# A change to a kernel

A Trainium2 kernel in Tile for eight cores. Each change is traced through the code before it is run; then its result is given, and at the end why.

## The inputs

From the reference program:

~~~python
kernel_name = 'mk_seq_preln_d1_jaxref_r8_9670b2'
~~~

The reference program's inputs, by name, type and shape, before any split over the cores:

~~~text
L0_attn_x: bfloat16 [16, 256, 128]
L0_attn_Wq: bfloat16 [128, 128]
L0_attn_Wk: bfloat16 [128, 128]
L0_attn_Wv: bfloat16 [128, 128]
L0_attn_Wo: bfloat16 [128, 128]
L0_ffn_Wqkv: bfloat16 [6, 128, 3072]
L0_ffn_q_scale: bfloat16 [6, 64]
L0_ffn_k_scale: bfloat16 [6, 64]
L0_ffn_Wo: bfloat16 [6, 1024, 128]
L0_ffn_ln_g: bfloat16 [6, 128]
L0_ffn_ln_b: bfloat16 [6, 128]
L0_ffn_W1: bfloat16 [6, 128, 682]
L0_ffn_b1: bfloat16 [6, 682]
L0_ffn_W2: bfloat16 [6, 341, 128]
L0_ffn_b2: bfloat16 [6, 128]
~~~

## The kernel

This version passes the check below.

~~~python
import contextlib
import math
import ml_dtypes
import numpy as np
from concourse import bass, mybir
from concourse.alu_op_type import AluOpType as Alu
F32 = mybir.dt.float32
BF = mybir.dt.bfloat16
Act = mybir.ActivationFunctionType
AX = mybir.AxisListType
DEPTH = 6
NEG = -1.0e30
def input_shard_spec():
    return {"L0_attn_x": (("core_a", "core_b", "hbm"), None, None)}
def _consts():
    cols = {}
    parts = []
    def add(name, arr):
        a = np.zeros((128, arr.shape[1]), np.float32)
        a[: arr.shape[0]] = arr
        o = sum(p.shape[1] for p in parts)
        cols[name] = (o, arr.shape[1])
        parts.append(a)
    add("ident", np.eye(128))
    add("ones", np.full((128, 128), 1.0 / 128))
    add("center", np.eye(128) - 1.0 / 128)
    p = np.arange(128)
    add("tri", np.where(p[None, :] > p[:, None], NEG, 0))
    E4 = np.zeros((128, 2, 32))
    for which in range(2):
        for half in range(2):
            E4[half * 64:(half + 1) * 64, which, 2 * half + which] = 1
    add("E", E4.reshape(128, 64))
    pm = np.zeros((128, 128))
    pm[p, p ^ 32] = 1
    add("perm", pm)
    m = np.zeros((128, 2, 4, 2, 32), np.float32)
    a = p % 32
    b = np.arange(32)
    m[:, :, :, 0, :] = np.where(b[None, :] < a[:, None], NEG, 0)[:, None, None]
    m[:, :, :, 1, :] = np.where(b[None, :] > a[:, None], NEG, 0)[:, None, None]
    m[:32, 0, :, 0, :] = NEG
    add("lmask", m.reshape(128, 512))
    return np.concatenate(parts, 1).astype(ml_dtypes.bfloat16), cols
def _rope():
    half = np.arange(0, 64, 2, dtype=np.float64)
    inv = 1.0 / 10000.0 ** (half / 64)
    t = np.arange(256, dtype=np.float64)
    fr = t[:, None] * inv[None, :]
    base = (half + 0.4 * 64) / (1.4 * 64)
    power = (t - 128) / 16
    sc = base[None, :] ** power[:, None]
    cos, sin = np.cos(fr), np.sin(fr)
    out = np.zeros((128, 4, 256), np.float32)
    for which in range(2):
        s = sc if which == 0 else 1.0 / sc
        C = np.concatenate([cos * s, cos * s], 1).T
        S = np.concatenate([sin * s, -sin * s], 1).T
        out[:64, 2 * which] = C
        out[64:, 2 * which] = C
        out[:64, 2 * which + 1] = S
        out[64:, 2 * which + 1] = S
    kb = np.full((128, 1), 0.5 * math.log(LNS), np.float32)
    for c in range(4):
        kb[[32 * c, 32 * c + 2]] += math.log(8.0)
    return np.concatenate([out.reshape(128, 1024), kb], 1)
def kernel(tc, ins, outs):
    with contextlib.ExitStack() as es:
        _Kernel(tc, ins, outs, es).run()
CH = [(0, 128), (128, 256), (341, 469), (469, 597), (256, 341), (597, 682)]
LNS = 65536.0
class _Kernel:
    def __init__(self, tc, ins, outs, es):
        self.tc, self.nc, self.ins, self.out = tc, tc.nc, ins, outs[0]
        self.cst = es.enter_context(tc.sbuf_pool(name="cst", bufs=1))
        self.wp = es.enter_context(tc.sbuf_pool(name="wp", bufs=2))
        self.dr = es.enter_context(tc.tile_pool(name="dr", bufs=2, space=bass.MemoryType.DRAM))
        self.ps = es.enter_context(tc.psum_pool(name="ps", bufs=3))
        self.wk = es.enter_context(tc.sbuf_pool(name="wk", bufs=2))
        self.W = {}
        self.cur = 0
        self.last_tab = None
        self.at = [(-1, 0), (-1, 0)]
        self.ready = 0
    def bank(self, tag, name, dt=F32):
        bufs = BANKS[tag]
        return self.ps.tile([128, 512 if dt == F32 else 1024], dt, name="%s_%d" % (name, self.cur), tag="ps_" + tag, bufs=bufs)
    def tab_op(self, ins):
        if self.last_tab is not None:
            self.tc.add_manual_dep(ins.ins, self.last_tab.ins.name, mybir.DependencyInfo(
                mybir.DependencyClass.NoSync, mybir.DependencyReason.DATA), reason="table order")
        self.last_tab = ins
        return ins
    def act(self, *a, **k):
        return self.tab_op(self.nc.scalar.activation(*a, **k))
    def C(self, name, rows=128):
        o, n = self.cc[name]
        return self.cb[:rows, o:o + n]
    def eng(self, e):
        return {"v": self.nc.vector, "p": self.nc.gpsimd, "s": self.nc.scalar}[e]
    def copy(self, e, dst, src):
        if e == "s":
            self.nc.scalar.copy(dst, src)
        else:
            self.eng(e).tensor_copy(dst, src)
    def queue(self, e):
        return {"y": self.nc.sync, "p": self.nc.gpsimd, "s": self.nc.scalar}[e]
    def pc(self, i, l):
        return self.pcol[:, i, l:l + 1]
    def setup(self):
        nc, ins, cst = self.nc, self.ins, self.cst
        cb_np, self.cc = _consts()
        cdram = nc.inline_tensor(cb_np, name="cbf")
        rdram = nc.inline_tensor(_rope(), name="rope")
        self.tab_op(nc.scalar.preload_act_table_set("natural_log_exp_and_others"))
        self.xrow = cst.tile([128, 2, 2, 128], BF, name="xrow")
        self.cb = cst.tile([128, cb_np.shape[1]], BF, name="cb")
        self.w0 = cst.tile([128, 4, 128], BF, name="w0")
        nc.sync.dma_start(self.xrow[:, 0], ins["L0_attn_x"][0, :, :].rearrange("(p i) d -> p i d", i=2))
        nc.scalar.dma_start(self.cb[:, 0:512], cdram[:, 0:512])
        for i, n in enumerate(["Wq", "Wk", "Wv", "Wo"]):
            (nc.sync if i % 2 else nc.scalar).dma_start(self.w0[:, i, :], ins["L0_attn_" + n][:, :])
        nc.sync.dma_start(self.xrow[:, 1], ins["L0_attn_x"][1, :, :].rearrange("(p i) d -> p i d", i=2))
        nc.sync.dma_start(self.cb[:, 512:], cdram[:, 512:])
        prow = cst.tile([6, 64 + 64 + 128 + 128 + 682 + 128], BF, name="prow")
        off = 0
        poff = {}
        for key, src, n in (("qs", "L0_ffn_q_scale", 64), ("ks", "L0_ffn_k_scale", 64), ("g", "L0_ffn_ln_g", 128),
                            ("b", "L0_ffn_ln_b", 128), ("b1", "L0_ffn_b1", 682), ("b2", "L0_ffn_b2", 128)):
            poff[key] = off
            nc.gpsimd.dma_start(prow[:, off:off + n], ins[src][:, :])
            off += n
        self.prow, self.poff = prow, poff
        rope = cst.tile([128, 1025], F32, name="rope")
        self.rope = rope[:, 0:1024].rearrange("p (a b c) -> p a b c", a=2, b=2)
        self.kb = rope[:, 1024:1025]
        self.load_layer(0)
        nc.sync.dma_start(rope[:], rdram[:, :])
        self.load_layer(1)
        self.epsb = cst.tile([128, 1], F32, name="epsb")
        nc.vector.memset(self.epsb[:], 1e-5)
        self.xs = {}
        for b in range(2):
            for k in range(2):
                t = cst.tile([128, 256], BF, name="xs%d%d" % (b, k))
                nc.vector.memset(t[64:128, 0:1], 0.0)
                self.xs[b, k] = t
        self.x1 = [cst.tile([128, 256], F32, name="x1_%d" % b) for b in range(2)]
        self.sres = [cst.tile([128, 256], F32, name="sres%d" % b) for b in range(2)]
        self.mine = [cst.tile([128, 256], BF, name="mine%d" % b) for b in range(2)]
        self.w0T = cst.tile([128, 4, 128], BF, name="w0T")
        self.w0p = cst.tile([128, 2, 16, 32], BF, name="w0p")
        nc.vector.memset(self.w0p[:], 0.0)
    def params(self):
        nc = self.nc
        pst = self.bank("s", "pst")
        self.pcol = self.cst.tile([128, 11, 6], F32, name="pcol")
        self.lnb = self.cst.tile([128, 6], BF, name="lnb")
        specs = [(i, h, k, 0, 64) for i, k in enumerate(("qs", "ks")) for h in (0, 64)]
        specs += [(2, 0, "g", 0, 128), (3, 0, "b", 0, 128), (4, 0, "b2", 0, 128)]
        specs += [(5 + i, 0, "b1", a, b) for i, (a, b) in enumerate(CH)]
        for i, o, k, a, b in specs:
            nc.tensor.matmul(pst[o:o + b - a, i * 6:i * 6 + 6], self.prow[:, self.poff[k] + a:self.poff[k] + b],
                             self.ident[:6, :6], start=True, stop=True)
        nc.vector.tensor_copy(self.pcol[:, 0:9, :], pst[:, 0:54].rearrange("p (a b) -> p a b", b=6))
        nc.vector.tensor_copy(self.pcol[:85, 9:11, :], pst[:85, 54:66].rearrange("p (a b) -> p a b", b=6))
        nc.vector.tensor_copy(self.lnb[:], self.pcol[:, 3, :])
    def load_layer(self, l):
        if l >= DEPTH:
            return
        nc, wp, ins = self.nc, self.wp, self.ins
        q = self.queue(PLACE["wq"] if l > 1 else "y")
        w = {}
        w["qkv"] = wp.tile([128, 3072], BF, name="qkv")
        q.dma_start(w["qkv"][:], ins["L0_ffn_Wqkv"][l, :, :])
        w["o"] = wp.tile([128, 8, 128], BF, name="wo")
        src = ins["L0_ffn_Wo"][l, :, :].rearrange("(g j d) n -> j d g n", g=4, j=4)
        for j in range(4):
            half, k = j // 2, j % 2
            q.dma_start(w["o"][half * 64:half * 64 + 64, k * 4:k * 4 + 4, :], src[j])
        w["1"] = wp.tile([128, 682], BF, name="w1")
        q.dma_start(w["1"][:], ins["L0_ffn_W1"][l, :, :])
        w["2"] = wp.tile([128, 3, 128], BF, name="w2")
        q.dma_start(w["2"][:, 0:2, :], ins["L0_ffn_W2"][l, 0:256, :].rearrange("(c p) n -> p c n", p=128))
        q.dma_start(w["2"][:85, 2, :], ins["L0_ffn_W2"][l, 256:341, :])
        self.W[l] = w
    def prep_layer(self, l, eng):
        if l >= DEPTH:
            return
        self.ready = l + 1
        nc, wp, w = self.nc, self.wp, self.W[l]
        w["tab"] = wp.tile([128, 2, 2, 256], BF, name="tab", bufs=2)
        for i in (1, 0):
            eng.tensor_scalar(w["tab"][:, i], self.rope[:, i], self.pc(i, l), None, Alu.mult)
        w["1g"] = wp.tile([128, 682], BF, name="w1g", bufs=2)
        eng.tensor_scalar(w["1g"][:], w["1"][:], self.pc(2, l), None, Alu.mult)
        pb = self.bank("s", "pb")
        for i, (a, b) in enumerate(CH):
            nc.tensor.matmul(pb[:b - a, i:i + 1], w["1"][:, a:b], self.lnb[:, l:l + 1], start=True, stop=True)
        w["bias"] = wp.tile([128, 6], F32, name="bias")
        nc.vector.tensor_tensor(w["bias"][:, 0:4], pb[:, 0:4], self.pcol[:, 5:9, l], Alu.add)
        nc.vector.tensor_tensor(w["bias"][:85, 4:6], pb[:85, 4:6], self.pcol[:85, 9:11, l], Alu.add)
    def ahead(self):
        n = len(self.W)
        if n < DEPTH and min(self.at) >= (n - 2, len(STEPS) - 1) and self.at[0] >= (n - 1, AHEAD[0]):
            self.load_layer(n)
        n = self.ready
        if 2 <= n < len(self.W) and self.at[0] >= (n - 1, AHEAD[1]):
            self.prep_layer(n, self.eng(PLACE["prep"][2]))
    def layernorm(self, b, src_b, src_sub, out_dt):
        nc, wk = self.nc, self.wk
        pm = self.bank("u", "pm")
        if out_dt == BF:
            nc.tensor.matmul(pm[:, 0:256], self.center, src_b, start=True, stop=True)
            xc = pm[:, 0:256]
        else:
            nc.tensor.matmul(pm[:, 0:256], self.ones, src_b, start=True, stop=True)
            xc = wk.tile([128, 256], out_dt, name="xc%d" % b, bufs=1)
            nc.vector.tensor_tensor(xc[:], src_sub, pm[:, 0:256], Alu.subtract)
        sq = wk.tile([128, 256], BF, name="lnsq%d" % b)
        if out_dt == BF or PLACE["lnsq"][0] == "s":
            nc.scalar.activation(sq[:], xc[:], Act.Square)
        else:
            nc.vector.tensor_tensor(sq[:], xc[:], xc[:], Alu.mult)
        nc.tensor.matmul(pm[:, 256:512], self.ones, sq[:], start=True, stop=True)
        ve = wk.tile([128, 256], F32, name="ve%d" % b, bufs=1)
        self.act(ve[:], pm[:, 256:512], Act.Ln, bias=self.epsb[:])
        rs = wk.tile([128, 256], out_dt, name="rs%s%d" % ("f" if out_dt == F32 else "b", b), bufs=1)
        self.act(rs[:], ve[:], Act.Exp, scale=-0.5)
        return xc, rs
    def shift(self, b, k):
        nc, xs, s = self.nc, self.xs[b, k], self.sres[b]
        self.copy(PLACE["shift"][2 * k], xs[0:64, :], s[0:64, :])
        self.copy(PLACE["shift"][2 * k + 1], xs[64:128, 1:256], s[64:128, 0:255])
        return xs
    def w0_prep(self):
        nc = self.nc
        pw = self.bank("s", "pw", BF)
        for i in range(4):
            nc.tensor.transpose(pw[:, i * 128:(i + 1) * 128], self.w0[:, i, :], self.ident)
        nc.vector.tensor_copy(self.w0T[:], pw[:, 0:512].rearrange("p (a b) -> p a b", a=4))
        nc.vector.tensor_copy(self.w0p[:, :, :, 0:8], self.w0T[:, 0:2, :].rearrange("p a (h d) -> p a h d", d=8))
    def first(self, b):
        nc, wk, ident = self.nc, self.wk, self.ident
        pxt = self.bank("s", "pxt", BF)
        for i in range(2):
            nc.tensor.transpose(pxt[:, i * 128:(i + 1) * 128], self.xrow[:, b, i, :], ident)
        x0 = wk.tile([128, 256], F32, name="x0_%d" % b, bufs=1)
        xb0 = wk.tile([128, 256], BF, name="xb0_%d" % b, bufs=1)
        pv_ = pxt[:, 0:256].rearrange("p (i q) -> p q i", i=2)
        nc.vector.tensor_copy(xb0[:].rearrange("p (q i) -> p q i", i=2), pv_)
        nc.scalar.copy(x0[:].rearrange("p (q i) -> p q i", i=2), pv_)
        yield 1.0
        xc, rs = self.layernorm(b, xb0[:], x0[:], BF)
        xn = wk.tile([128, 256], BF, name="xn0_%d" % b, bufs=1)
        nc.vector.tensor_tensor(xn[:], xc[:], rs[:], Alu.mult)
        yield 1.5
        if b == 0:
            self.w0_prep()
        qkT = wk.tile([128, 2, 4, 256], BF, name="qkT%d" % b, bufs=1, tag="kt%d" % b)
        for g2 in range(2):
            for which in range(2):
                pq = self.bank("u", "pq")
                for k in range(2):
                    g = g2 * 2 + k
                    nc.tensor.matmul(pq[:, k * 256:(k + 1) * 256],
                                     self.w0p[:, which, 4 * g:4 * g + 4, :].rearrange("p a b -> p (a b)"), xn[:],
                                     start=True, stop=True)
                dst = qkT[:, which, 2 * g2:2 * g2 + 2, :].rearrange("p a b -> p (a b)")
                f = 1.0 if which else 1.0 / math.sqrt(8.0)
                if PLACE["qk0"][2 * g2 + which] == "s":
                    nc.scalar.activation(dst, pq[:], Act.Copy, scale=f)
                else:
                    nc.vector.tensor_scalar(dst, pq[:], f, None, Alu.mult)
            yield L0["proj"]
        v9 = wk.tile([128, 2, 16, 9], BF, name="v9_%d" % b, bufs=1)
        nc.gpsimd.memset(v9[:], 1.0)
        pvv = self.bank("u", "pvv")
        for t in range(2):
            nc.tensor.matmul(pvv[:, t * 128:(t + 1) * 128], xn[:, t * 128:(t + 1) * 128], self.w0T[:, 2, :],
                             start=True, stop=True)
        nc.vector.tensor_copy(v9[:, :, :, 0:8], pvv[:, 0:256].rearrange("p (t h d) -> p t h d", t=2, d=8))
        yield 0.5
        po = self.bank("o", "po0")
        nmx = wk.tile([128, 16, 3], F32, name="nmx%d" % b, bufs=1)
        nm1 = wk.tile([128, 16], F32, name="nm1_%d" % b, bufs=1)
        S, P = {}, {}
        def scores(h):
            s = S[h] = self.bank(L0["s"], "s0")
            g, j = h // 4, h % 4
            r = slice(32 * j, 32 * j + 8)
            tri2 = self.C("tri").unsqueeze(1).to_broadcast([128, 2, 128])
            nc.tensor.matmul(s[:, 0:512].rearrange("p (a b) -> p a b", b=256)[:, :, 0:128], self.ident, tri2, start=True,
                             stop=False, skip_group_check=True)
            nc.tensor.matmul(s[:, 0:128], qkT[r, 0, g, 0:128], qkT[r, 1, g, 0:128], start=False, stop=False,
                             skip_group_check=True)
            nc.tensor.matmul(s[:, 128:384], qkT[r, 0, g, 128:256], qkT[r, 1, g, 0:256], start=False, stop=True,
                             skip_group_check=True)
            nc.vector.tensor_reduce(nmx[:, h, :], s[:, 0:384].rearrange("p (a b) -> p a b", a=3), AX.X, Alu.max,
                                    negate=True)
            self.eng(PLACE["nm1"][h]).tensor_tensor(nm1[:, h:h + 1], nmx[:, h, 1:2], nmx[:, h, 2:3], Alu.min)
        def soft(h):
            if h % 2 == 0:
                P[h // 2] = wk.tile([128, 1024], BF, name="P0_%d" % b, tag="P%d" % b)[:, 0:768].rearrange("p (a b) -> p a b", a=2)
            p = P[h // 2]
            s = S.pop(h)
            self.act(p[:, h % 2, 0:128], s[:, 0:128], Act.Exp, bias=nmx[:, h, 0:1])
            self.act(p[:, h % 2, 128:384], s[:, 128:384], Act.Exp, bias=nm1[:, h:h + 1])
        def pv(hp):
            p = P.pop(hp)
            ptp = self.bank("s", "ptp", BF)
            for i in range(6):
                nc.tensor.transpose(ptp[:, i * 128:(i + 1) * 128], p[:, i // 3, (i % 3) * 128:(i % 3 + 1) * 128],
                                    ident)
            pt = wk.tile([128, 1280], BF, name="pt0_%d" % b, tag="PT%d" % b)[:, 0:768].rearrange("p (a b) -> p a b", a=2)
            dst = pt.rearrange("p a b -> p (a b)")
            self.copy(PLACE["pt0"][hp], dst, ptp[:, 0:768])
            for k in range(2):
                h = 2 * hp + k
                o0 = po[:, h * 9:h * 9 + 9]
                o1 = po[:, 144 + h * 9:144 + h * 9 + 9]
                nc.tensor.matmul(o0, pt[:, k, 0:128], v9[:, 0, h, :], start=True, stop=True)
                nc.tensor.matmul(o1, pt[:, k, 128:256], v9[:, 0, h, :], start=True, stop=False)
                nc.tensor.matmul(o1, pt[:, k, 256:384], v9[:, 1, h, :], start=False, stop=True)
        d1, d2 = L0["lag"]
        for h in range(16 + d2):
            if h < 16:
                scores(h)
            if d1 <= h < 16 + d1:
                soft(h - d1)
            if h >= d2 and (h - d2) % 2 == 0 and h - d2 < 16:
                pv((h - d2) // 2)
            yield L0["head"]
        aT = wk.tile([128, 256], BF, name="aT%d" % b, bufs=1)
        pat = self.bank("s", "pat", BF)
        rd = wk.tile([128, 2, 16], F32, name="rd0_%d" % b, bufs=1)
        pov = po[:, 0:288].rearrange("p (t h d) -> p t h d", t=2, d=9)
        nc.vector.reciprocal(rd[:], pov[:, :, :, 8])
        ar = wk.tile([128, 2, 16, 8], BF, name="ar0_%d" % b, bufs=1)
        for t in range(2):
            nc.vector.tensor_tensor(ar[:, t], pov[:, t, :, 0:8], rd[:, t].unsqueeze(2).to_broadcast([128, 16, 8]),
                                    Alu.mult)
            nc.tensor.transpose(pat[:, t * 128:(t + 1) * 128], ar[:, t].rearrange("p h d -> p (h d)"), ident)
        nc.vector.tensor_copy(aT[:], pat[:, 0:256])
        yield 1.0
        py0 = self.bank("s", "py0")
        nc.tensor.matmul(py0[:, 0:256], self.w0T[:, 3, :], aT[:], start=True, stop=True)
        x1 = self.x1[b]
        nc.vector.tensor_tensor(x1[:], x0[:], py0[:, 0:256], Alu.add)
        nc.vector.tensor_copy(xb0[:], x1[:])
        yield 1.0
        xc, rs = self.layernorm(b, xb0[:], x1[:], F32)
        nc.vector.tensor_tensor(self.sres[b][:], xc[:], rs[:], Alu.mult)
        yield 1.0
    def layer(self, b, l):
        nc, wk, ident, w = self.nc, self.wk, self.ident, self.W[l]
        qkv, tab = w["qkv"], w["tab"]
        xs = self.shift(b, 0)
        yield 0.5
        kt = wk.tile([128, 8, 256], BF, name="kt%d" % b, bufs=1, tag="kt%d" % b)
        qt = wk.tile([128, 8, 256], BF, name="qt%d" % b, bufs=1)
        raws, sqs, rbs = {}, {}, {}
        def raw(which, c2):
            gp = c2 // 2
            if gp not in sqs:
                sqs[gp] = wk.tile([128, 2, 4, 256], BF, name="sq%d" % b, bufs=1)
            p = self.bank("u", "pA")
            for k in range(2):
                base = 1024 * which + (2 * c2 + k) * 128
                nc.tensor.matmul(p[:, k * 256:(k + 1) * 256], qkv[:, base:base + 128], xs[:], start=True, stop=True)
            a = raws[which, c2] = wk.tile([128, 2, 256], BF, name="a%d" % b, bufs=8)
            self.copy(PLACE["a"][2 * c2 + which], a[:].rearrange("p a b -> p (a b)"), p[:])
            sq = sqs[gp][:, which, 2 * (c2 % 2):2 * (c2 % 2) + 2, :]
            e = PLACE["sq"][2 * c2 + which]
            if e == "s":
                nc.scalar.activation(sq.rearrange("p a b -> p (a b)"), p[:], Act.Square)
            else:
                self.eng(e).tensor_tensor(sq, a[:], a[:], Alu.mult)
        def rr(gp):
            sq = sqs.pop(gp)
            pss = self.bank("u", "pss")
            for which in range(2):
                for c4 in range(4):
                    nc.tensor.matmul(pss[32 * c4:32 * c4 + 32, 0:256], self.C("E")[:, which * 32:which * 32 + 32],
                                     sq[:, which, c4, :], start=(which == 0), stop=(which == 1), skip_group_check=True)
            ss = wk.tile([128, 256], F32, name="ss%d" % b)
            nc.vector.tensor_scalar(ss[:], pss[:, 0:256], 1e-24, None, Alu.max)
            ln = wk.tile([128, 256], F32, name="lnss%d" % b)
            self.act(ln[:], ss[:], Act.Ln, scale=LNS)
            r = wk.tile([128, 256], BF, name="r%d" % b)
            self.act(r[:], ln[:], Act.Exp, scale=-0.5, bias=self.kb[:, 0:1])
            rd = self.dr.tile([128, 256], BF, name="rd%d" % b)
            self.queue(PLACE["rq"][0]).dma_start(rd[:], r[:])
            rb = rbs[gp] = wk.tile([128, 4, 2, 256], BF, name="rb%d" % b, bufs=2)
            rv = rd[:].rearrange("(c x w) t -> x c (w t)", x=16, w=2)
            for hh in range(2):
                self.queue(PLACE["rq"][1 + hh]).dma_start(rb[64 * hh:64 * hh + 64].rearrange("p c w t -> p c (w t)"),
                                  rv[hh].unsqueeze(0).to_broadcast([64, 4, 512]))
        def rot(which, c2):
            a = raws.pop((which, c2))
            o = 2 * (c2 % 2)
            rb = rbs[c2 // 2][:, o:o + 2, which, :]
            mode = PLACE["rot"][2 * c2 + which]
            if mode != "o":
                ar = wk.tile([128, 2, 256], BF, name="ar%d" % b, bufs=2)
                self.eng(mode).tensor_tensor(ar[:], a[:], rb, Alu.mult)
                a = ar
            u = wk.tile([128, 2, 2, 256], BF, name="u%d" % b, bufs=3)
            self.eng(PLACE["u"][2 * c2 + which]).tensor_tensor(u[:], a[:].unsqueeze(1).to_broadcast([128, 2, 2, 256]),
                                    tab[:, which].unsqueeze(2).to_broadcast([128, 2, 2, 256]), Alu.mult)
            p = self.bank("u", "pR")
            nc.tensor.matmul(p[:], ident, u[:, 0].rearrange("p a b -> p (a b)"), start=True, stop=False)
            nc.tensor.matmul(p[:], self.C("perm"), u[:, 1].rearrange("p a b -> p (a b)"), start=False, stop=True)
            dst = (qt if which == 0 else kt)[:, 2 * c2:2 * c2 + 2, :]
            if mode != "o":
                nc.scalar.copy(dst.rearrange("p a b -> p (a b)"), p[:])
            else:
                nc.vector.tensor_tensor(dst, rb, p[:].rearrange("p (a b) -> p a b", a=2), Alu.mult)
        v4 = wk.tile([128, 8, 256], BF, name="v4_%d" % b, bufs=1)
        wv = qkv[:, 2048:3072].rearrange("p (g j d) -> p j g d", g=4, j=4)
        def values(w2):
            pv = self.bank("u", "pv4")
            for wi in range(2):
                for j in range(4):
                    wd = 2 * w2 + wi
                    nc.tensor.matmul(pv[32 * j:32 * j + 32, wi * 256:wi * 256 + 256],
                                     xs[:, 32 * wd:32 * wd + 32], wv[:, j], start=True, stop=True)
            self.copy(PLACE["v4"][w2], v4[:, 2 * w2:2 * w2 + 2, :].rearrange("p a b -> p (a b)"), pv[:])
        Ps, Pns, PTs, Ss = {}, {}, {}, {}
        def s1(gp, half):
            pS = self.bank("s", "pS")
            nc.tensor.matmul(pS[:], ident, self.C("lmask"), start=True, stop=False, skip_group_check=True)
            hp = slice(64 * half, 64 * half + 64)
            for wd in range(8):
                t, gq = wd // 4, wd % 4
                for c4 in range(4):
                    c = 4 * gp + c4
                    col = (t * 4 + c4) * 64
                    o = slice(32 * gq, 32 * gq + 32)
                    lo = 32 if wd == 0 else 0
                    nc.tensor.matmul(pS[o, col + lo:col + 64], qt[hp, c, 32 * wd:32 * wd + 32],
                                     kt[hp, c, 32 * wd - 32 + lo:32 * wd + 32], start=False, stop=False,
                                     skip_group_check=True)
            nm = wk.tile([128, 8], BF, name="nm%d" % b)
            nc.vector.tensor_reduce(nm[:], pS[:].rearrange("p (a b) -> p a b", b=64), AX.X, Alu.max, negate=True)
            Ss[gp, half] = pS, nm
        def s2(gp, half):
            pS, nm = Ss.pop((gp, half))
            if half == 0:
                Ps[gp] = wk.tile([128, 1024], BF, name="P%d" % b, tag="P%d" % b)[:].rearrange("p (x a h b) -> p x a h b", x=2, a=8, h=2)
            P = Ps[gp]
            nc.tensor.matmul(pS[:], ident, nm[:].unsqueeze(2).to_broadcast([128, 8, 64]), start=False, stop=True,
                             skip_group_check=True)
            self.act(P[:, :, :, half, :].rearrange("p x a b -> p a x b"),
                     pS[:].rearrange("p (a x b) -> p a x b", a=8, x=2), Act.Exp)
        def norm(gp, half):
            eng = self.eng(PLACE["pn"][2 * gp + half])
            P = Ps[gp]
            if half == 0:
                Pns[gp] = wk.tile([128, 2, 8, 2, 32], BF, name="Pn%d" % b)
            den = wk.tile([128, 8], F32, name="den%d" % b)
            nc.vector.tensor_reduce(den[:], P[:, :, :, half, :].rearrange("p x a b -> p a x b"), AX.XY, Alu.add)
            rden = wk.tile([128, 8], F32, name="rden%d" % b)
            nc.vector.reciprocal(rden[:], den[:])
            eng.tensor_tensor(Pns[gp][:, :, :, half, :].rearrange("p x a b -> p a x b"),
                              P[:, :, :, half, :].rearrange("p x a b -> p a x b"),
                              rden[:].unsqueeze(2).unsqueeze(3).to_broadcast([128, 8, 2, 32]), Alu.mult)
        def trans(gp):
            Pn = Pns.pop(gp)
            pT = self.bank("s", "pT", BF)
            PT = wk.tile([128, 1280], BF, name="PT%d" % b, tag="PT%d" % b)
            for x_ in range(2):
                for t in range(2):
                    for gh in range(2):
                        a = (t * 2 + gh) * 2
                        o = gh * 512 + (1 - x_) * 256 + t * 128
                        nc.tensor.transpose(pT[:, o:o + 128], Pn[:, x_, a:a + 2, :, :].rearrange("p a h b -> p (a h b)"),
                                            ident)
            for k in range(2):
                self.copy(PLACE["pt"][2 * gp + k], PT[:, 512 * k:512 * k + 512], pT[:, 512 * k:512 * k + 512]) if PLACE["pt"][2 * gp] != PLACE["pt"][2 * gp + 1] else None
            if PLACE["pt"][2 * gp] == PLACE["pt"][2 * gp + 1]:
                self.copy(PLACE["pt"][2 * gp], PT[:, 0:1024], pT[:])
            PTs[gp] = PT
        OT = wk.tile([128, 2, 4, 256], BF, name="OT%d" % b, bufs=1)
        def pvs(gp):
            PT = PTs.pop(gp)
            pO = [self.bank("o", "pO%d" % k) for k in range(2)]
            for gh in range(2):
                g = 2 * gp + gh
                for wd in range(8):
                    for j in range(4):
                        r = slice(32 * j, 32 * j + 32)
                        st = v4[r, wd, g * 64:g * 64 + 64]
                        po = pO[j % 2][64 * (j // 2):64 * (j // 2) + 64, gh * 256:(gh + 1) * 256]
                        base = gh * 512 + 32 * wd
                        if wd == 7:
                            mv = PT[r, base:base + 32]
                            o_ = po[:, 32 * wd:32 * wd + 32]
                        else:
                            mv = PT[r, base:base + 576].rearrange("p (a k) -> p a k", k=288)[:, :, 0:32]
                            o_ = po[:, 32 * wd:32 * wd + 64].rearrange("p (a k) -> p a k", a=2)
                        nc.tensor.matmul(o_, st, mv, start=(wd == 0 and gh == 0), stop=(wd == 7),
                                         skip_group_check=True)
            for k in range(2):
                self.copy(PLACE["ot"][2 * gp + k], OT[:, k, 2 * gp:2 * gp + 2, :].rearrange("p a b -> p (a b)"), pO[k][:])
        sres = self.sres[b]
        def proj():
            py = self.bank("u", "py")
            for i in range(4):
                nc.tensor.matmul(py[:, 0:256], w["o"][:, (i // 2) * 4 + i % 2, :], OT[:, i // 2, i % 2, :], start=(i == 0), stop=False)
            for i in range(4):
                nc.tensor.matmul(py[:, 0:256], w["o"][:, (i // 2) * 4 + 2 + i % 2, :], OT[:, i // 2, 2 + i % 2, :], start=False, stop=(i == 3))
            nc.vector.tensor_tensor(sres[:], sres[:], py[:, 0:256], Alu.add)
        box = {}
        def ln():
            x2 = self.shift(b, 1)
            xc, rs = self.layernorm(b, x2[:], x2[:], BF)
            xn = wk.tile([128, 256], BF, name="xn%d" % b, bufs=1)
            nc.vector.tensor_tensor(xn[:], xc[:], rs[:], Alu.mult)
            box["xn"] = xn
        def ffn1():
            xn = box["xn"]
            hid = wk.tile([128, 3, 256], BF, name="hid%d" % b, bufs=1)
            pags, ges = [], []
            for i, (ia, ig) in enumerate(((0, 2), (1, 3), (4, 5))):
                (a0, a1), (g0, g1) = CH[ia], CH[ig]
                n = a1 - a0
                pag = self.bank("u", "pag")
                nc.tensor.matmul(pag[:n, 256:512], w["1g"][:, g0:g1], xn[:], start=True, stop=True)
                nc.tensor.matmul(pag[:n, 0:256], w["1g"][:, a0:a1], xn[:], start=True, stop=True)
                ge = wk.tile([128, 256], BF, name="ge%d" % b, bufs=3)
                self.act(ge[:n], pag[:n, 256:512], Act.Gelu, bias=w["bias"][:n, ig:ig + 1])
                nc.vector.scalar_tensor_tensor(hid[:n, i, :], pag[:n, 0:256], w["bias"][:n, ia:ia + 1], ge[:n], Alu.add,
                                               Alu.mult)
            self.tab_op(nc.scalar.preload_act_table_set("natural_log_exp_and_others"))
            box["hid"] = hid
        def ffn2():
            hid = box["hid"]
            pf = self.bank("u", "pf")
            for i, n in enumerate((128, 128, 85)):
                nc.tensor.matmul(pf[:, 0:256], w["2"][:n, i, :], hid[:n, i, :], start=(i == 0), stop=(i == 2))
            nc.vector.scalar_tensor_tensor(sres[:], pf[:, 0:256], self.pc(4, l), sres[:], Alu.add, Alu.add)
        do = {"raw": raw, "rr": rr, "val": values, "rot": rot, "s1": s1, "s2": s2, "norm": norm, "trans": trans, "pvs": pvs,
              "proj": proj, "ln": ln, "ffn1": ffn1, "ffn2": ffn2}
        for i, (name, *args, cost) in enumerate(STEPS):
            do[name](*args)
            self.at[b] = (l, i)
            self.ahead()
            yield cost
    def last(self, b):
        nc, wk = self.nc, self.wk
        fin = wk.tile([128, 2, 128], BF, name="fin%d" % b, bufs=1)
        tv = lambda t: t[:].rearrange("p (q i) -> p i q", i=2)
        nc.vector.tensor_tensor(fin[:], tv(self.x1[b]), tv(self.sres[b]), Alu.add)
        pfin = self.bank("s", "pfin", BF)
        for i in range(2):
            nc.tensor.transpose(pfin[:, i * 128:(i + 1) * 128], fin[:, i, :], self.ident)
        nc.vector.tensor_copy(self.mine[b][:], pfin[:, 0:256])
        self.gather(b)
        yield 1.0
    def stream(self, b):
        yield from self.first(b)
        for l in range(DEPTH):
            yield from self.layer(b, l)
        yield from self.last(b)
    def run(self):
        nc, tc = self.nc, self.tc
        self.setup()
        self.ident, self.ones, self.center = self.C("ident"), self.C("ones"), self.C("center")
        def extra(g):
            first = True
            n = 0
            for c in g:
                yield c
                n += 1
                if n == L0["prep"][0]:
                    self.params()
                if n == L0["prep"][1]:
                    self.prep_layer(0, self.eng(PLACE["prep"][0]))
                if n == L0["prep"][2]:
                    self.prep_layer(1, self.eng(PLACE["prep"][1]))
        streams = [extra(self.stream(0)), self.stream(1)]
        t = [0.0, OFFSET]
        while streams[0] is not None or streams[1] is not None:
            b = min((i for i in range(2) if streams[i] is not None), key=lambda i: t[i])
            try:
                self.cur = b
                t[b] += next(streams[b])
            except StopIteration:
                streams[b] = None
    def gather(self, b):
        nc, tc = self.nc, self.tc
        every = self.cst.tile([128, 8, 256], BF, name="every%d" % b)
        with tc.collective(replica_groups=[list(range(8))], shared_outs=[every[:]], sems=1) as col:
            (recv,) = col.sems
            col.remote_dma_broadcast_einops(every[:], self.mine[b][:], remote_sem=recv, repeat="R p f -> S p R f")
            col.wait_inc(recv, 16, acquire=[every[:]])
        nc.sync.dma_start(self.out[:, :, :].rearrange("(r s) (p i) d -> s p r (i d)", s=2, i=2)[b], every[:])
OFFSET = 15.0
L0 = {'proj': 1.0, 'head': 1.2, 'lag': [2, 4], 's': 'u', 'prep': [13, 14, 20]}
AHEAD = [12, 20]
BANKS = {'u': 3, 's': 2, 'o': 2}
PLACE = {'a': 'sssssvss',
 'lnsq': 'vs',
 'nm1': 'vvvvvvvvvvvvvvvv',
 'ot': 'sssv',
 'pn': 'pppv',
 'prep': 'vpp',
 'pt': 'ssvs',
 'pt0': 'vvvvvvvv',
 'qk0': 'svsv',
 'rot': 'oooooopo',
 'rq': 'yyy',
 'shift': 'svvs',
 'sq': 'vpsvsvsv',
 'u': 'vpvvvvpp',
 'v4': 'vsss',
 'wq': 'y'}
STEPS = [('raw', 1, 1, 1.2), ('raw', 1, 0, 1.2), ('raw', 0, 0, 1.2), ('raw', 0, 1, 1.2), ('rr', 0, 0.0),
 ('raw', 1, 2, 1.2), ('raw', 0, 2, 1.2), ('raw', 1, 3, 0.7), ('val', 0, 1.3), ('raw', 0, 3, 1.2),
 ('rr', 1, 0.0), ('rot', 1, 1, 1.2), ('rot', 1, 0, 1.2), ('rot', 0, 0, 1.2), ('val', 1, 0.8),
 ('rot', 0, 1, 1.2), ('s1', 0, 0, 0.0), ('rot', 1, 2, 1.2), ('rot', 0, 2, 1.2), ('s1', 0, 1, 0.0),
 ('s2', 0, 0, 0.0), ('s2', 0, 1, 0.0), ('norm', 0, 0, 0.0), ('rot', 1, 3, 1.2), ('rot', 0, 3, 1.2),
 ('norm', 0, 1, 0.0), ('s1', 1, 1, 0.0), ('val', 3, 1.0), ('s1', 1, 0, 0.0), ('s2', 1, 0, 0.0),
 ('val', 2, 1.0), ('trans', 0, 0.8), ('s2', 1, 1, 0.0), ('norm', 1, 0, 2.0), ('pvs', 0, 1.0),
 ('norm', 1, 1, 1.0), ('trans', 1, 1.0), ('pvs', 1, 1.0), ('proj', 1.0), ('ln', 1.0), ('ffn1', 1.5),
 ('ffn2', 1.0)]
~~~

## The check

Each version is built for the chip and then run in the instruction-level simulator with its race detector on. The run must end, and the outputs must be finite and agree with the reference within bounds. A version can fail by a data race, a semaphore race, a deadlock, NaN or inf, wrong values, a read of memory that it has not written, or a refusal by the build. The simulator fills memory that was never written with NaN and refuses most reads of bytes that still belong to an earlier tile. Tile gives a tile its slot at its first write; tiles of one tag take their slots in the order in which the code first writes them, while other ready work may be reordered; a deadlock over slots is found when the kernel is built.

## Change 1, to the kernel above

~~~diff
--- before.py
+++ after.py
@@ -63,7 +63,10 @@
     kb = np.full((128, 1), 0.5 * math.log(LNS), np.float32)
     for c in range(4):
         kb[[32 * c, 32 * c + 2]] += math.log(8.0)
-    return np.concatenate([out.reshape(128, 1024), kb], 1)
+    cap = np.full((128, 1), 1e12, np.float32)
+    for c in range(4):
+        cap[[32 * c, 32 * c + 2]] *= 8.0
+    return np.concatenate([out.reshape(128, 1024), kb, cap], 1).astype(np.float32)
 def kernel(tc, ins, outs):
     with contextlib.ExitStack() as es:
         _Kernel(tc, ins, outs, es).run()
@@ -131,9 +134,9 @@
             nc.gpsimd.dma_start(prow[:, off:off + n], ins[src][:, :])
             off += n
         self.prow, self.poff = prow, poff
-        rope = cst.tile([128, 1025], F32, name="rope")
+        rope = cst.tile([128, 1026], F32, name="rope")
         self.rope = rope[:, 0:1024].rearrange("p (a b c) -> p a b c", a=2, b=2)
-        self.kb = rope[:, 1024:1025]
+        self.kb = rope[:, 1024:1026]
         self.load_layer(0)
         nc.sync.dma_start(rope[:], rdram[:, :])
         self.load_layer(1)
@@ -209,7 +212,7 @@
             self.prep_layer(n, self.eng(PLACE["prep"][2]))
     def layernorm(self, b, src_b, src_sub, out_dt):
         nc, wk = self.nc, self.wk
-        pm = self.bank("u", "pm")
+        pm = self.bank(TAG["pm"], "pm")
         if out_dt == BF:
             nc.tensor.matmul(pm[:, 0:256], self.center, src_b, start=True, stop=True)
             xc = pm[:, 0:256]
@@ -260,7 +263,7 @@
         qkT = wk.tile([128, 2, 4, 256], BF, name="qkT%d" % b, bufs=1, tag="kt%d" % b)
         for g2 in range(2):
             for which in range(2):
-                pq = self.bank("u", "pq")
+                pq = self.bank(TAG["pq"], "pq")
                 for k in range(2):
                     g = g2 * 2 + k
                     nc.tensor.matmul(pq[:, k * 256:(k + 1) * 256],
@@ -275,7 +278,7 @@
             yield L0["proj"]
         v9 = wk.tile([128, 2, 16, 9], BF, name="v9_%d" % b, bufs=1)
         nc.gpsimd.memset(v9[:], 1.0)
-        pvv = self.bank("u", "pvv")
+        pvv = self.bank(TAG["pvv"], "pvv")
         for t in range(2):
             nc.tensor.matmul(pvv[:, t * 128:(t + 1) * 128], xn[:, t * 128:(t + 1) * 128], self.w0T[:, 2, :],
                              start=True, stop=True)
@@ -286,7 +289,7 @@
         nm1 = wk.tile([128, 16], F32, name="nm1_%d" % b, bufs=1)
         S, P = {}, {}
         def scores(h):
-            s = S[h] = self.bank(L0["s"], "s0")
+            s = S[h] = self.bank(TAG["s0"][h % 4], "s0")
             g, j = h // 4, h % 4
             r = slice(32 * j, 32 * j + 8)
             tri2 = self.C("tri").unsqueeze(1).to_broadcast([128, 2, 128])
@@ -364,7 +367,7 @@
             gp = c2 // 2
             if gp not in sqs:
                 sqs[gp] = wk.tile([128, 2, 4, 256], BF, name="sq%d" % b, bufs=1)
-            p = self.bank("u", "pA")
+            p = self.bank(TAG["pA"], "pA")
             for k in range(2):
                 base = 1024 * which + (2 * c2 + k) * 128
                 nc.tensor.matmul(p[:, k * 256:(k + 1) * 256], qkv[:, base:base + 128], xs[:], start=True, stop=True)
@@ -378,17 +381,16 @@
                 self.eng(e).tensor_tensor(sq, a[:], a[:], Alu.mult)
         def rr(gp):
             sq = sqs.pop(gp)
-            pss = self.bank("u", "pss")
+            pss = self.bank(TAG["pss"], "pss")
             for which in range(2):
                 for c4 in range(4):
                     nc.tensor.matmul(pss[32 * c4:32 * c4 + 32, 0:256], self.C("E")[:, which * 32:which * 32 + 32],
                                      sq[:, which, c4, :], start=(which == 0), stop=(which == 1), skip_group_check=True)
-            ss = wk.tile([128, 256], F32, name="ss%d" % b)
-            nc.vector.tensor_scalar(ss[:], pss[:, 0:256], 1e-24, None, Alu.max)
             ln = wk.tile([128, 256], F32, name="lnss%d" % b)
-            self.act(ln[:], ss[:], Act.Ln, scale=LNS)
+            self.act(ln[:], pss[:, 0:256], Act.Ln, scale=LNS)
             r = wk.tile([128, 256], BF, name="r%d" % b)
             self.act(r[:], ln[:], Act.Exp, scale=-0.5, bias=self.kb[:, 0:1])
+            nc.vector.tensor_scalar(r[:], r[:], self.kb[:, 1:2], None, Alu.min)
             rd = self.dr.tile([128, 256], BF, name="rd%d" % b)
             self.queue(PLACE["rq"][0]).dma_start(rd[:], r[:])
             rb = rbs[gp] = wk.tile([128, 4, 2, 256], BF, name="rb%d" % b, bufs=2)
@@ -408,7 +410,7 @@
             u = wk.tile([128, 2, 2, 256], BF, name="u%d" % b, bufs=3)
             self.eng(PLACE["u"][2 * c2 + which]).tensor_tensor(u[:], a[:].unsqueeze(1).to_broadcast([128, 2, 2, 256]),
                                     tab[:, which].unsqueeze(2).to_broadcast([128, 2, 2, 256]), Alu.mult)
-            p = self.bank("u", "pR")
+            p = self.bank(TAG["pR"], "pR")
             nc.tensor.matmul(p[:], ident, u[:, 0].rearrange("p a b -> p (a b)"), start=True, stop=False)
             nc.tensor.matmul(p[:], self.C("perm"), u[:, 1].rearrange("p a b -> p (a b)"), start=False, stop=True)
             dst = (qt if which == 0 else kt)[:, 2 * c2:2 * c2 + 2, :]
@@ -419,7 +421,7 @@
         v4 = wk.tile([128, 8, 256], BF, name="v4_%d" % b, bufs=1)
         wv = qkv[:, 2048:3072].rearrange("p (g j d) -> p j g d", g=4, j=4)
         def values(w2):
-            pv = self.bank("u", "pv4")
+            pv = self.bank(TAG["pv4"], "pv4")
             for wi in range(2):
                 for j in range(4):
                     wd = 2 * w2 + wi
@@ -459,7 +461,12 @@
             if half == 0:
                 Pns[gp] = wk.tile([128, 2, 8, 2, 32], BF, name="Pn%d" % b)
             den = wk.tile([128, 8], F32, name="den%d" % b)
-            nc.vector.tensor_reduce(den[:], P[:, :, :, half, :].rearrange("p x a b -> p a x b"), AX.XY, Alu.add)
+            if PLACE["den"][2 * gp + half] == "v":
+                nc.vector.tensor_reduce(den[:], P[:, :, :, half, :].rearrange("p x a b -> p a x b"), AX.XY, Alu.add)
+            else:
+                pp = wk.tile([128, 8, 32], F32, name="pp%d" % b)
+                nc.gpsimd.tensor_tensor(pp[:], P[:, 0, :, half, :], P[:, 1, :, half, :], Alu.add)
+                nc.vector.tensor_reduce(den[:], pp[:], AX.X, Alu.add)
             rden = wk.tile([128, 8], F32, name="rden%d" % b)
             nc.vector.reciprocal(rden[:], den[:])
             eng.tensor_tensor(Pns[gp][:, :, :, half, :].rearrange("p x a b -> p a x b"),
@@ -505,7 +512,7 @@
                 self.copy(PLACE["ot"][2 * gp + k], OT[:, k, 2 * gp:2 * gp + 2, :].rearrange("p a b -> p (a b)"), pO[k][:])
         sres = self.sres[b]
         def proj():
-            py = self.bank("u", "py")
+            py = self.bank(TAG["py"], "py")
             for i in range(4):
                 nc.tensor.matmul(py[:, 0:256], w["o"][:, (i // 2) * 4 + i % 2, :], OT[:, i // 2, i % 2, :], start=(i == 0), stop=False)
             for i in range(4):
@@ -525,7 +532,7 @@
             for i, (ia, ig) in enumerate(((0, 2), (1, 3), (4, 5))):
                 (a0, a1), (g0, g1) = CH[ia], CH[ig]
                 n = a1 - a0
-                pag = self.bank("u", "pag")
+                pag = self.bank(TAG["pag"], "pag")
                 nc.tensor.matmul(pag[:n, 256:512], w["1g"][:, g0:g1], xn[:], start=True, stop=True)
                 nc.tensor.matmul(pag[:n, 0:256], w["1g"][:, a0:a1], xn[:], start=True, stop=True)
                 ge = wk.tile([128, 256], BF, name="ge%d" % b, bufs=3)
@@ -536,7 +543,7 @@
             box["hid"] = hid
         def ffn2():
             hid = box["hid"]
-            pf = self.bank("u", "pf")
+            pf = self.bank(TAG["pf"], "pf")
             for i, n in enumerate((128, 128, 85)):
                 nc.tensor.matmul(pf[:, 0:256], w["2"][:n, i, :], hid[:n, i, :], start=(i == 0), stop=(i == 2))
             nc.vector.scalar_tensor_tensor(sres[:], pf[:, 0:256], self.pc(4, l), sres[:], Alu.add, Alu.add)
@@ -596,32 +603,22 @@
             col.remote_dma_broadcast_einops(every[:], self.mine[b][:], remote_sem=recv, repeat="R p f -> S p R f")
             col.wait_inc(recv, 16, acquire=[every[:]])
         nc.sync.dma_start(self.out[:, :, :].rearrange("(r s) (p i) d -> s p r (i d)", s=2, i=2)[b], every[:])
-OFFSET = 15.0
-L0 = {'proj': 1.0, 'head': 1.2, 'lag': [2, 4], 's': 'u', 'prep': [13, 14, 20]}
+OFFSET = 8.0
+L0 = {"proj": 1.0, "head": 1.0, "lag": (2, 4), "prep": (14, 14, 14)}
 AHEAD = [12, 20]
-BANKS = {'u': 3, 's': 2, 'o': 2}
-PLACE = {'a': 'sssssvss',
- 'lnsq': 'vs',
- 'nm1': 'vvvvvvvvvvvvvvvv',
- 'ot': 'sssv',
- 'pn': 'pppv',
- 'prep': 'vpp',
- 'pt': 'ssvs',
- 'pt0': 'vvvvvvvv',
- 'qk0': 'svsv',
- 'rot': 'oooooopo',
- 'rq': 'yyy',
- 'shift': 'svvs',
- 'sq': 'vpsvsvsv',
- 'u': 'vpvvvvpp',
- 'v4': 'vsss',
- 'wq': 'y'}
-STEPS = [('raw', 1, 1, 1.2), ('raw', 1, 0, 1.2), ('raw', 0, 0, 1.2), ('raw', 0, 1, 1.2), ('rr', 0, 0.0),
- ('raw', 1, 2, 1.2), ('raw', 0, 2, 1.2), ('raw', 1, 3, 0.7), ('val', 0, 1.3), ('raw', 0, 3, 1.2),
- ('rr', 1, 0.0), ('rot', 1, 1, 1.2), ('rot', 1, 0, 1.2), ('rot', 0, 0, 1.2), ('val', 1, 0.8),
- ('rot', 0, 1, 1.2), ('s1', 0, 0, 0.0), ('rot', 1, 2, 1.2), ('rot', 0, 2, 1.2), ('s1', 0, 1, 0.0),
- ('s2', 0, 0, 0.0), ('s2', 0, 1, 0.0), ('norm', 0, 0, 0.0), ('rot', 1, 3, 1.2), ('rot', 0, 3, 1.2),
- ('norm', 0, 1, 0.0), ('s1', 1, 1, 0.0), ('val', 3, 1.0), ('s1', 1, 0, 0.0), ('s2', 1, 0, 0.0),
- ('val', 2, 1.0), ('trans', 0, 0.8), ('s2', 1, 1, 0.0), ('norm', 1, 0, 2.0), ('pvs', 0, 1.0),
- ('norm', 1, 1, 1.0), ('trans', 1, 1.0), ('pvs', 1, 1.0), ('proj', 1.0), ('ln', 1.0), ('ffn1', 1.5),
- ('ffn2', 1.0)]
+TAG = {"pm": "u", "pq": "u", "pvv": "u", "pA": "u", "pss": "u", "pR": "u", "pv4": "u", "py": "u", "pag": "u", "pf": "u",
+       "s0": "uuuu"}
+BANKS = {"u": 3, "s": 2, "o": 2, "w": 1}
+PLACE = {"shift": "vvvv", "a": "ssssssss", "sq": "svsvsvsv", "u": "vvvvvvpp", "v4": "ssss", "pt": "vvvv", "ot": "ssss",
+         "rq": "yyy", "wq": "y", "pn": "pppv",
+         "rot": "oooooooo", "qk0": "svsv", "nm1": "v" * 16, "pt0": "vvsvvsvv", "prep": "vpp", "lnsq": "ss", "den": "vvvv"}
+STEPS = [
+    ("raw", 1, 0, 1.2), ("raw", 0, 0, 1.2), ("raw", 1, 1, 1.2), ("raw", 0, 1, 1.2), ("rr", 0, 0.0),
+    ("raw", 1, 2, 1.2), ("raw", 0, 2, 1.2), ("raw", 1, 3, 1.2), ("raw", 0, 3, 1.2), ("rr", 1, 0.0),
+    ("val", 0, 0.8), ("val", 1, 0.8), ("rot", 1, 0, 1.2), ("rot", 0, 0, 1.2), ("rot", 1, 1, 1.2), ("rot", 0, 1, 1.2),
+    ("s1", 0, 0, 0.0), ("rot", 1, 2, 1.2), ("s1", 0, 1, 0.0), ("s2", 0, 0, 0.0), ("rot", 0, 2, 1.2), ("s2", 0, 1, 0.0),
+    ("norm", 0, 0, 0.0), ("rot", 1, 3, 1.2), ("norm", 0, 1, 0.0), ("rot", 0, 3, 1.2), ("trans", 0, 0.8),
+    ("s1", 1, 0, 0.0), ("s1", 1, 1, 0.0), ("val", 2, 1.0), ("s2", 1, 0, 0.0), ("val", 3, 1.0), ("s2", 1, 1, 0.0),
+    ("norm", 1, 0, 1.0), ("pvs", 0, 1.0), ("norm", 1, 1, 1.0), ("trans", 1, 1.0), ("pvs", 1, 1.0),
+    ("proj", 1.0), ("ln", 1.0), ("ffn1", 1.5), ("ffn2", 1.0),
+]
~~~

### Trace

1. The diff, in order.
   - `_rope`: appends a column `cap` (1e12, times 8 on rows 32c and 32c+2) and casts to float32. The result is 128 x 1026.
   - `setup`: the `rope` tile widens to 1026 and `self.kb` covers two columns.
   - `layernorm`, `pq`, `pvv`, `s0`, `pA`, `pss`, `pR`, `pv4`, `py`, `pag`, `pf`: PSUM tags come from `TAG`, all "u".
   - `rr`: the `ss` tile and its `max` with 1e-24 go. `Ln` reads `pss` directly, and a Vector `min` on `r` against `self.kb[:, 1:2]` is added.
   - `norm`: gains a GpSimd branch chosen by `PLACE["den"]`.
   - Constants: OFFSET 8, new L0, `BANKS` gains "w": 1, new PLACE, new STEPS.

2. Constants and shapes. `out.reshape(128, 1024)`, `kb` and `cap` concatenate to 1024+1+1 = 1026, matching the tile and `dma_start(rope[:], rdram[:, :])`. The `Exp` bias is still `self.kb[:, 0:1]`, and the new scalar is `self.kb[:, 1:2]`, a [128, 1] float32 operand in SBUF. A pointer scalar may have its own dtype, so float32 beside bf16 `r` is legal. Growth is 4 bytes per partition, and two `ss` tiles per stream vanish.

3. PSUM space. `BANKS` sums to 3+2+2+1 = 8, but no call uses "w", so seven banks are taken. Each bank tile is 2 KiB, which fits the eight banks.

4. PLACE and STEPS lookups. `a`, `sq`, `u`, `rot` and `pt0` have 8 letters; `v4`, `pt`, `ot`, `pn`, `den`, `qk0` and `shift` have 4; `nm1` has 16. `den` is "vvvv", so the GpSimd branch never runs. `pt` all "v" takes the single copy `PT[:, 0:1024]` from `pT[:]`. `lnsq` starts with "s", so in the F32 call of `layernorm` Square runs on `xc` in SBUF. GpSimd entries in `u`, `pn` and `prep` touch SBUF only.

5. Are all `a` tiles alive at once? The new order traces eight `raw` steps before the first `rot`, and `a%d` has bufs=8, so all eight fit. Layer l+1 reuses them after that layer's `rot` reads. `sq%d` has bufs=1: `raw(1,2)` first writes `sqs[1]` after `rr(0)` in code, so it waits only on earlier matmuls. Every `rot(., 0..1)` follows `rr(0)` and every `rot(., 2..3)` follows `rr(1)`, so `rbs` is populated.

6. Attention order. `s1(0,*)` needs `rot` for c2 = 0 and 1, all four of which precede it. `s1(1,*)` follows `rot(0,3)`. `pvs(0)` follows `trans(0)` and all four `val` steps. `pvs(1)` follows `trans(1)` and both `norm(1,*)`. All inputs are written first.

7. Could the "s" slots deadlock through the table chain? A pair of `pS` banks fills the tag, and `tab_op` orders every Exp. The danger is one stream's `s2` being chained ahead of the slot holder's `s2` while needing that slot. Both streams have the same costs, so stream 1 lags by 8. Within a layer `s1(0,0)` is at 16.5, `s1(0,1)` and `s2(0,0)` at 17.7, `s2(0,1)` at 18.9, and `s1(1,*)` at 22.1 with `s2(1,*)` at 23.1 and 24.1. With stream 0 at 22.1 to 24.1, stream 1 is at 14.1 to 16.1, in `rot`, which uses "u". With stream 1 at 22.1 to 24.1, stream 0 is at 30.1 to 32.1, in the projection and feed-forward work. No crossed hold appears.

8. The "o" slots. `po0` of each stream takes one. Stream 0's `first` costs about 28 and its `pvs(0)` comes near 53; stream 1's `first` ends near 36. Thus `pO` is traced after both `po0` tiles have been read out.

9. The "u" slots with lag 2. Two streams in their heads can want four `s0` banks against three slots. The sequence A0, B0, A1, B1 makes B1 wait for A0. `soft(A0)` depends on A0, `nmx`, `nm1` and earlier table ops, and earlier Exps use earlier banks. The wait drains.

10. Preparation at 14. `params`, `prep_layer(0)` and `prep_layer(1)` run in that order at yield 14 of stream 0, long before `layer` reads `w["tab"]`. `load_layer(1)` was in `setup`. Layer 2 is loaded once stream 1 has ended layer 0 and stream 0 has reached (1, 12), and is prepared at step 20. The order holds.

11. What does `Ln` read now? `_consts` sets `E4[half * 64:(half + 1) * 64, which, 2 * half + which] = 1`, so only columns 0 to 3 of each 32-column stationary are nonzero. The matmul writes `pss[32 * c4:32 * c4 + 32, 0:256]`, all 32 rows. Rows 32c4+4 to 32c4+31 are sums of finite values times zero: exactly 0.0. They are written, so this is no uninitialised read, yet 112 of 128 rows hold zero on every call.

12. Before, `tensor_scalar(ss[:], pss[:, 0:256], 1e-24, None, Alu.max)` lifted these rows, giving ln(65536e-24), about -44.2, and r about 1e12. Now `self.act(ln[:], pss[:, 0:256], Act.Ln, scale=LNS)` takes ln(0 * 65536). Mathematically this is minus infinity. The Trainium skill's activation-table page says that zero inputs get a per-function special result after the affine; it does not print the one for Ln.

13. Does the `min` cure it? The `Exp` with scale -0.5 turns minus infinity into plus infinity in bf16 `r`, and the `min` then gives 1e12 or 8e12. The values stored to `rd` are finite, and `rv[hh]` with hh 0 and 1 reads only rows 0 to 3 of each 32. The final output is therefore unharmed numerically. But `ln` and `r` hold infinities before the cap, and the check's class covers inf on the way.

14. Are the used rows equal to before? For nonzero sums, the old clamp below 1e-24 and the new cap agree: `exp(0.5*log(65536))` cancels LNS, and q rows get the factor 8 in both. Token 0 has zeros in its shifted half only, so its sums are normally positive.

15. Weighing. Races, slots and shapes close. The only certain event is step 12: Ln of exact zeros in the first `rr`, producing infinity in intermediate tiles. If infinities on the way were tolerated, the cap would make the version right. The forecast is a nonfinite value at that first Ln.

Verdict before the run: it produces NaN or inf (chance of passing: 36 in 100).

### Result

The version produced NaN or inf.

~~~text
concourse.bass_interp.WorkerFailure: Worker process crashed during simulation: 1 (exit code 1), 2 (exit code 1), 3 (exit code 1), 4 (exit code 1), 5 (exit code 1), 6 (exit code 1), 7 (exit code 1), 8 (exit code 1)
Worker 1 raised bass_rust.NonfiniteError: dt.float32@pss_0_895_set:[[512, 128], [1, 256]]_acted has 28672 nonfinite elements, 87.5%
(The other workers' errors are in this exception's `raised`, and on stderr.)
~~~

## Trying a fix

Steps 11 and 12 found it: the message's pss_0_895 over 128 x 256 has 28672 nonfinite elements, which is 112 rows times 256, or 87.5%. The `Ln` needs a positive floor inside it, as the later `min` comes too late; `layernorm` already has `epsb`.

~~~diff
--- before.py
+++ after.py
@@ -143,4 +143,6 @@
         self.epsb = cst.tile([128, 1], F32, name="epsb")
         nc.vector.memset(self.epsb[:], 1e-5)
+        self.lnz = cst.tile([128, 1], F32, name="lnz")
+        nc.vector.memset(self.lnz[:], 1e-24 * LNS)
         self.xs = {}
         for b in range(2):
@@ -388,5 +390,5 @@
                                      sq[:, which, c4, :], start=(which == 0), stop=(which == 1), skip_group_check=True)
             ln = wk.tile([128, 256], F32, name="lnss%d" % b)
-            self.act(ln[:], pss[:, 0:256], Act.Ln, scale=LNS)
+            self.act(ln[:], pss[:, 0:256], Act.Ln, scale=LNS, bias=self.lnz[:])
             r = wk.tile([128, 256], BF, name="r%d" % b)
             self.act(r[:], ln[:], Act.Exp, scale=-0.5, bias=self.kb[:, 0:1])
~~~

A zero row now gives `Ln` the value 6.5536e-20, the same number as the old clamp gave, so `ln` is about -44.2 and `r` about 1e12 or 8e12. Ordinary sums swamp the bias. The direct read of `pss` and the `min` stay. One 4-byte column per partition is added and no PSUM slot. The build had already passed, so slot deadlocks are unlikely; a later race or value fault that the first `rr` hid remains the risk. Chance of passing: 90 in 100.

The patched version passed the check.

The run confirms that a positive `bias` inside `Ln` ends the nonfinite value; it was not run on a chip. The patch cures the fault and gives up nothing of the change: the direct `pss` read and the `min` stay, though the bias already holds `r` to about its cap. The forecast's "or 8e12" is false for a zero row: `cap` is 8e12 only on rows 32c and 32c+2, and rows 32c+4 to 32c+31 get about 1e12.

## Why change 1 failed

The deciding rule, that a nonfinite result of an activation stops the run, comes from the message; the check's statement lists NaN or inf as a failure but asks for finiteness only of the outputs. Before the change, the `max` with 1e-24 into `ss` kept zero from `Ln`. The Trainium skill's activation-table page gives zero a special result after the affine. On a chip those rows of `rd` would still go unread: only the checker objects.

The trace in hindsight. Step 11 found the zero rows and step 12 decided the case. Step 11 is loose in "only columns 0 to 3 of each 32-column stationary are nonzero": each block has two nonzero columns, 0 and 2 for `which` 0 and 1 and 3 for `which` 1, and the two accumulated matmuls together leave rows 4 to 31 of each block at zero.

Step 13 is false in "the `min` then gives 1e12 or 8e12" for the infinite rows: they are never rows 32c or 32c+2, so they would get 1e12. The infinity after Exp was not seen, since the simulator stopped at Ln.

Step 9 undercounts in "can want four `s0` banks": each stream traces `scores(h)` before `soft(h - 2)`, so with both streams in their heads five banks can be traced and not yet read by their Exps. Its argument that the wait drains does not depend on that number.

Step 7 is false in "stream 0 is at 30.1 to 32.1, in the projection": `proj` starts at 29.1, and `ln` and `ffn1` start at 30.1 and 31.1.

The first result settles step 12's doubt about Ln of zero in the simulator, and step 15's about infinities being tolerated. The pass of the patched version bears out that races, slots and shapes close.

To carry over. When a floor in front of a logarithm is replaced by a cap after the exponential, list every row the logarithm reads, including rows that zero stationary columns fill and nothing uses later, because the simulator checks the intermediate values too.
